# A change to a kernel

A Trainium2 kernel in Tile for eight cores. Each change is traced through the code before it is run; then its result is given, and at the end why.

## The inputs

From the reference program:

~~~python
kernel_name = 'mk_macaron_d1_jaxref_r8_fc11b5'
_drawn_inputs = setup_float32
def setup_float32(seed: int=0):
    np.random.seed(seed)
    _w = jnp.asarray
    def _L0_attn_setup():
        import math
        import jax, jax.numpy as jnp
        import numpy as np
        EMBED_DIM = 128
        NUM_HEADS = 16
        HEAD_DIM = EMBED_DIM // NUM_HEADS
        def _xavier(key, fan_in, fan_out):
            lim = math.sqrt(6.0 / (fan_in + fan_out))
            return jax.random.uniform(key, (fan_out, fan_in), jnp.float32, -lim, lim)
        key = jax.random.key(0)
        kx, kq, kk, kv, ko = jax.random.split(key, 5)
        B, L = (4, 256)
        x = jax.random.normal(kx, (B, L, EMBED_DIM), jnp.float32)
        return {'x': x, 'wq': _xavier(kq, EMBED_DIM, EMBED_DIM), 'bq': jnp.zeros((EMBED_DIM,), jnp.float32), 'wk': _xavier(kk, EMBED_DIM, EMBED_DIM), 'bk': jnp.zeros((EMBED_DIM,), jnp.float32), 'wv': _xavier(kv, EMBED_DIM, EMBED_DIM), 'bv': jnp.zeros((EMBED_DIM,), jnp.float32), 'wo': _xavier(ko, EMBED_DIM, EMBED_DIM), 'bo': jnp.zeros((EMBED_DIM,), jnp.float32)}
    _L0_attn_in = _L0_attn_setup()
    def _L0_ffn_setup():
        import jax, jax.numpy as jnp
        import numpy as np
        EMB = 128
        FF = 4 * EMB
        def _ternary(w):
            scale = jnp.maximum(jnp.mean(jnp.abs(w)), 1e-08)
            w_t = jnp.clip(jnp.round(w / scale), -1.0, 1.0)
            return w + jax.lax.stop_gradient(w_t - w)
        key = jax.random.key(0)
        kx, k1, k2, kb1, kb2 = jax.random.split(key, 5)
        x = jax.random.normal(kx, (4, 256, EMB), dtype=jnp.float32)
        lim1 = 1.0 / np.sqrt(EMB)
        lim2 = 1.0 / np.sqrt(FF)
        W1 = jax.random.uniform(k1, (FF, EMB), jnp.float32, -lim1, lim1)
        b1 = jax.random.uniform(kb1, (FF,), jnp.float32, -lim1, lim1)
        W2 = jax.random.uniform(k2, (EMB, FF), jnp.float32, -lim2, lim2)
        b2 = jax.random.uniform(kb2, (EMB,), jnp.float32, -lim2, lim2)
        return {'x': x, 'W1': W1, 'b1': b1, 'W2': W2, 'b2': b2}
    _L0_ffn_in = _L0_ffn_setup()
    _d = {'L0_attn_x': _L0_attn_in['x'], 'L0_attn_wq': _L0_attn_in['wq'], 'L0_attn_bq': _L0_attn_in['bq'], 'L0_attn_wk': _L0_attn_in['wk'], 'L0_attn_bk': _L0_attn_in['bk'], 'L0_attn_wv': _L0_attn_in['wv'], 'L0_attn_bv': _L0_attn_in['bv'], 'L0_attn_wo': _L0_attn_in['wo'], 'L0_attn_bo': _L0_attn_in['bo'], 'L0_ffn_W1': _L0_ffn_in['W1'], 'L0_ffn_b1': _L0_ffn_in['b1'], 'L0_ffn_W2': _L0_ffn_in['W2'], 'L0_ffn_b2': _L0_ffn_in['b2']}
    _x0 = _d['L0_attn_x']
    _d['L0_attn_x'] = jax.random.normal(jax.random.fold_in(jax.random.key(0), 1), (16, 512, 128), dtype=_x0.dtype)
    del _x0
    return _d
def setup_float32(seed=0):
    import zlib
    import numpy as np
    out = dict(_drawn_inputs(seed))
    spreads = {'L0_attn_bq': (0.0, 0.8),
     'L0_attn_bk': (0.0, 2.0),
     'L0_attn_bv': (0.0, 0.8),
     'L0_attn_bo': (0.0, 2.0)}
    factors = {'L0_attn_wq': 8.0,
     'L0_attn_wk': 8.0,
     'L0_attn_wv': 8.0,
     'L0_attn_wo': 8.0,
     'L0_ffn_b1': 8.0,
     'L0_ffn_b2': 64.0}
    for name, (base, spread) in spreads.items():
        noise = np.random.default_rng([zlib.crc32(name.encode()), seed]).standard_normal(out[name].shape)
        drawn = base * np.exp(spread * noise) if base else spread * noise
        out[name] = jnp.asarray(drawn.astype(out[name].dtype))
    for name, factor in factors.items():
        out[name] = (out[name] * factor).astype(out[name].dtype)
    return out
def setup_inputs():
    return {k: jnp.asarray(v).astype(jnp.bfloat16) for k, v in setup_float32(0).items()}
~~~

## The kernel

This version passes the check below.

~~~python
import concourse.bass as bass
import concourse.tile as tile
from concourse import mybir
from concourse.masks import make_identity
F32 = mybir.dt.float32
F16 = mybir.dt.float16
U32 = mybir.dt.uint32
I32 = mybir.dt.int32
U16 = mybir.dt.uint16
BF16 = mybir.dt.bfloat16
ALU = mybir.AluOpType
ACT = mybir.ActivationFunctionType
AX = mybir.AxisListType
MS = 64.0
SHIFT = 70.0
ZMAX = 1e33
def input_shard_spec():
    return {"L0_attn_x": (("core_a", "core_b", "hbm"), None, None)}
def kernel(tc, ins, outs):
    nc = tc.nc
    x, out = ins["L0_attn_x"], outs[0]
    NB = x.shape[0]
    E = mybir.EngineType
    with (
        tc.tile_pool(name="const", bufs=1) as cp,
        tc.tile_pool(name="work", bufs=2) as wp,
        tc.tile_pool(name="pp", bufs=7) as pp,
        tc.tile_pool(name="psS", bufs=2, space=bass.MemoryType.PSUM) as psS,
        tc.tile_pool(name="psM", bufs=3, space=bass.MemoryType.PSUM) as psM,
        tc.manual_schedule(engines={E.PE, E.Activation, E.DVE, E.Pool}),
    ):
        xin = [cp.tile([128, 4, 128], BF16, name=f"xin{b}") for b in range(NB)]
        xv = [x[b].rearrange("(p c) d -> p c d", c=4) for b in range(NB)]
        w1 = cp.tile([128, 4, 128], BF16, name="w1")
        w2 = cp.tile([128, 512], BF16, name="w2")
        wl = {n: cp.tile([128, 128], BF16, name=n) for n in ("wq", "wk", "wv", "wo")}
        b1b = cp.tile([128, 4], BF16, name="b1b")
        b2b = cp.tile([128, 128], BF16, name="b2b")
        bob = cp.tile([128, 128], BF16, name="bob")
        brow = cp.tile([1, 1, 128], BF16, name="brow")
        bvc = cp.tile([128, 1], BF16, name="bvc")
        nc.scalar.dma_start(out=w1[:], in_=ins["L0_ffn_W1"].rearrange("(p c) d -> p c d", c=4))
        nc.sync.dma_start(out=xin[0][:], in_=xv[0])
        nc.sync.dma_start(out=w2[:], in_=ins["L0_ffn_W2"][:, :])
        nc.scalar.preload_act_table_set("gelu_and_others")
        nc.scalar.dma_start(out=xin[1][:], in_=xv[1])
        nc.sync.dma_start(out=b1b[:], in_=ins["L0_ffn_b1"].rearrange("(p c) -> p c", c=4))
        nc.sync.dma_start(out=b2b[:], in_=ins["L0_ffn_b2"][:].partition_broadcast(128))
        for n in ("wk", "wq", "wv", "wo"):
            nc.sync.dma_start(out=wl[n][:], in_=ins["L0_attn_" + n][:, :])
        nc.sync.dma_start(out=brow[:, 0, :], in_=ins["L0_attn_bq"].rearrange("(o e) -> o e", o=1))
        nc.sync.dma_start(out=bvc[:], in_=ins["L0_attn_bv"].rearrange("(e o) -> e o", o=1))
        nc.sync.dma_start(out=bob[:], in_=ins["L0_attn_bo"][:].partition_broadcast(128))
        wz = cp.tile([128, 512], BF16, name="wz")
        nc.vector.memset(wz[:].bitcast(U32), 0)
        def warm(n, pool=psM):
            pw = pool.tile([128, 512], F32, tag="A" if pool is psM else "S", name="pw")
            for _ in range(n):
                nc.tensor.matmul(out=pw[:], lhsT=wz[:, 0:128], rhs=wz[:], start=True, stop=True)
        idb = cp.tile([128, 128], BF16, name="idb")
        make_identity(nc, idb[:])
        nhalf = cp.tile([128, 4], F32, name="nhalf")
        nc.gpsimd.memset(nhalf[:], -0.5)
        wqk = cp.tile([128, 2, 2, 8, 16], BF16, name="wqk")
        nc.vector.memset(wqk[:].rearrange("p a g j i -> p (a g j i)").bitcast(U32), 0)
        nmax = []
        for i in range(2):
            t = cp.tile([128, 2, 16, 16], BF16, name=f"nmax{i}")
            nc.vector.memset(t[:].rearrange("p a h i -> p (a h i)").bitcast(U32), 0)
            nmax.append(t)
        onesf = cp.tile([128, 128], F32, name="onesf")
        nc.vector.memset(onesf[:], 1.0 / 65536.0)
        c256 = cp.tile([128, 128], BF16, name="c256")
        nc.vector.memset(c256[:], 1.0 / 256.0)
        c128 = cp.tile([128, 128], BF16, name="c128")
        nc.vector.memset(c128[:], 1.0 / 128.0)
        browp = cp.tile([1, 3, 16, 16], F16, name="browp")
        nc.vector.memset(browp[:].rearrange("p a h i -> p (a h i)").bitcast(U32), 0)
        idh = cp.tile([128, 128], F16, name="idh")
        nc.gpsimd.tensor_copy(out=idh[:], in_=idb[:])
        vx = cp.tile([128, NB * 16, 4, 9], F16, name="vx")
        nc.gpsimd.memset(vx[:, :, :, 8:9], 1.0)
        kt = []
        for b in range(NB):
            t = cp.tile([128, 4, 16, 16], F16, name=f"kt{b}")
            nc.gpsimd.memset(t[:].rearrange("p c h i -> p (c h i)").bitcast(U32), 0)
            kt.append(t)
        negm = cp.tile([128, 1], F16, name="negm")
        nc.gpsimd.memset(negm[:], -1.0 / 512.0)
        def stats(st, xs, c):
            nc.vector.bn_stats(out=st[:, c, :], in_=xs[:, c, :])
        def rstd(mv, st, rs, c0, n):
            for c in range(c0, c0 + n):
                nc.vector.bn_aggr(out=mv[:, c, :], in_=st[:, c, :])
            nc.vector.tensor_scalar(out=rs[:, c0 : c0 + n], in0=mv[:, c0 : c0 + n, 1], scalar1=1e-5, scalar2=None, op0=ALU.add)
            nc.gpsimd.tensor_tensor(out=rs[:, c0 : c0 + n], in0=rs[:, c0 : c0 + n], in1=nhalf[:, :n], op=ALU.pow)
        def ln_tiles(n, tag):
            return [wp.tile([128, n, k] if k else [128, n], F32, tag=f"{tag}{nm}", name=nm) for nm, k in (("st", 6), ("mv", 2), ("rs", 0))]
        def ln_stats(xs, n, tag):
            st, mv, rs = ln_tiles(n, tag)
            for c0 in range(0, n, 2):
                stats(st, xs, c0)
                stats(st, xs, c0 + 1)
                rstd(mv, st, rs, c0, 2)
            return mv, rs
        def normalize(xs, n, tag, mv, rs, eng):
            xn = wp.tile([128, n, 128], F16, tag=tag + "xn", name="xn")
            for c in range(n):
                eng.tensor_scalar(out=xn[:, c, :], in0=xs[:, c, :], scalar1=mv[:, c, 0:1], scalar2=rs[:, c : c + 1],
                                  op0=ALU.subtract, op1=ALU.mult)
            return xn
        def turn(xn, n):
            ptt = psM.tile([128, n, 128], F16, tag="A", name="ptt")
            for c in range(n):
                nc.tensor.transpose(ptt[:, c, :], xn[:, c, :], idh[:])
            return ptt
        def ln_apply(xs, n, tag, mv, rs, xT=None):
            ptt = turn(normalize(xs, n, tag, mv, rs, nc.vector), n)
            if xT is None:
                xT = cp.tile([128, n, 128], F16, name=tag + "xT")
            nc.vector.tensor_copy(out=xT[:], in_=ptt[:])
            return xT
        def begin_hidden(n):
            phs = []
            for c0 in (0, 2):
                tile_ = psS.tile([128, 2, 512 if n > 2 else n * 128], F32, tag="S", name="ph")
                ph = tile_[:, :, : n * 128]
                for c in (0, 1) if n > 2 else (slice(0, 2),):
                    chunks = slice(c0, c0 + 2) if n <= 2 else slice(c0 + c, c0 + c + 1)
                    width = 2 if n <= 2 else 1
                    nc.tensor.matmul(out=ph if n <= 2 else ph[:, c : c + 1, :], lhsT=b1T[:],
                                     rhs=idb[0:4, chunks].unsqueeze(2).to_broadcast([4, width, n * 128]), start=True, stop=False)
                phs.append(ph)
            return phs
        def hidden(xT, n, tag, phs=None):
            hs = wp.tile([128, 4, n, 128], F16, tag=tag + "h", name="hs")
            phs = phs or begin_hidden(n)
            for c0 in (0, 2):
                ph = phs[c0 // 2]
                for c in range(2):
                    nc.tensor.matmul(out=ph[:, c, :], lhsT=w1T[:, c0 + c, :], rhs=xT.rearrange("p n t -> p (n t)"), start=False, stop=(c == 1 or n > 2))
                nc.scalar.activation(out=hs[:, c0 : c0 + 2].rearrange("p c n t -> p c (n t)"), in_=ph, func=ACT.Gelu)
                yield hs
        def all_of(gen):
            r = None
            for r in gen:
                pass
            return r
        def project_out(hs, n, py, resid):
            nc.tensor.matmul(out=py[:], lhsT=c256[:], rhs=b2b[:].unsqueeze(1).to_broadcast([128, n, 128]), start=True, stop=False)
            if resid is not None:
                nc.tensor.matmul(out=py[:], lhsT=idb[:], rhs=resid, start=False, stop=False)
            yield
            for c in range(4):
                for t in range(n):
                    nc.tensor.matmul(out=py[:, t, :], lhsT=hs[:, c, t, :], rhs=w2T[:, c, :], start=False, stop=(c == 3 and t == n - 1))
                yield
        wsum = cp.tile([128, 2], F32, name="wsum")
        thr = cp.tile([128, 2], F32, name="thr")
        nthr = cp.tile([128, 2], F32, name="nthr")
        def tern_sum(w, i, name):
            junk = cp.tile([128, 512], BF16, name=name + "j")
            nc.scalar.activation(out=junk[:], in_=w, func=ACT.Abs, accum_out=wsum[:, i : i + 1])
            pm = psM.tile([128, 512], F32, tag="A", name="pm")
            nc.tensor.matmul(out=pm[:, 0:1], lhsT=onesf[:], rhs=wsum[:, i : i + 1], start=True, stop=True)
            return pm
        def tern_cut(w, i, val, name, pm, between=None):
            nc.vector.tensor_scalar(out=thr[:, i : i + 1], in0=pm[:, 0:1], scalar1=1e-8, scalar2=0.5, op0=ALU.max, op1=ALU.mult)
            nc.vector.tensor_scalar(out=nthr[:, i : i + 1], in0=thr[:, i : i + 1], scalar1=-1.0, scalar2=None, op0=ALU.mult)
            pos = cp.tile([128, 512], BF16, name=name + "p")
            nc.vector.tensor_scalar(out=pos[:], in0=w, scalar1=thr[:, i : i + 1], scalar2=val, op0=ALU.is_gt, op1=ALU.mult)
            if between is not None:
                between()
            neg = cp.tile([128, 512], BF16, name=name + "n")
            nc.vector.tensor_scalar(out=neg[:], in0=w, scalar1=nthr[:, i : i + 1], scalar2=val, op0=ALU.is_lt, op1=ALU.mult)
            t = cp.tile([128, 512], BF16, name=name + "t")
            nc.vector.tensor_tensor(out=t[:], in0=pos[:], in1=neg[:], op=ALU.subtract)
            return t
        w1f = w1[:].rearrange("p c d -> p (c d)")
        warm(7)
        mv0, rs0 = ln_stats(xin[0], 4, "l10")
        pm1 = tern_sum(w1f, 0, "t1")
        warm(2)
        pm2 = tern_sum(w2[:], 1, "t2")
        warm(3)
        xn0 = wp.tile([128, 4, 128], F16, tag="l10xn", name="xn")
        nmr = cp.tile([128, 4], F32, name="nmr")
        def apply0(c0):
            nc.vector.scalar_tensor_tensor(out=nmr[:, c0 : c0 + 2], in0=mv0[:, c0 : c0 + 2, 0], scalar=-1.0, in1=rs0[:, c0 : c0 + 2], op0=ALU.mult, op1=ALU.mult)
            for c in range(c0, c0 + 2):
                nc.scalar.activation(out=xn0[:, c, :], in_=xin[0][:, c, :], func=ACT.Identity, scale=rs0[:, c : c + 1], bias=nmr[:, c : c + 1])
        st1, mv1, rs1 = ln_tiles(4, "l11")
        stats(st1, xin[1], 0)
        stats(st1, xin[1], 1)
        apply0(0)
        stats(st1, xin[1], 2)
        stats(st1, xin[1], 3)
        t1 = tern_cut(w1f, 0, 1.0, "t1", pm1, lambda: apply0(2))
        w1T = cp.tile([128, 4, 128], F16, name="w1T")
        pt = psM.tile([128, 4, 128], BF16, tag="A", name="pt1")
        for c in range(4):
            nc.tensor.transpose(pt[:, c, :], t1[:, c * 128 : (c + 1) * 128], idb[:])
        nc.scalar.copy(out=w1T[:], in_=pt[:])
        ptb = psM.tile([4, 128], BF16, tag="A", name="ptb")
        nc.tensor.transpose(ptb[:], b1b[:], idb[:])
        b1T = cp.tile([4, 128], BF16, name="b1T")
        nc.vector.tensor_copy(out=b1T[:], in_=ptb[:])
        ptt = turn(xn0, 4)
        xT1 = [cp.tile([128, 4, 128], F16, name=f"l1{b}xT") for b in range(NB)]
        nc.vector.tensor_copy(out=xT1[0][:], in_=ptt[:])
        rstd(mv1, st1, rs1, 0, 4)
        ids = cp.tile([128, 128], BF16, name="ids")
        nc.gpsimd.tensor_scalar(out=ids[:], in0=idb[:], scalar1=1.0 / MS, scalar2=0.0, op0=ALU.mult, op1=ALU.add)
        one1 = cp.tile([1, 1], F16, name="one1")
        nc.gpsimd.memset(one1[:], 1.0)
        nc.gpsimd.memset(browp[:, 1, :, 8:9], MS)
        nc.gpsimd.memset(browp[:, 2, :, 8:9], -SHIFT / MS)
        nc.gpsimd.tensor_scalar(out=browp[:, 0, :, 0:8], in0=brow[:, 0, :].rearrange("p (h i) -> p h i", h=16),
                                scalar1=0.25, scalar2=0.0, op0=ALU.mult, op1=ALU.add)
        bvb = cp.tile([128, 128], BF16, name="bvb")
        nc.gpsimd.tensor_copy(out=bvb[:], in_=bvc[:].to_broadcast([128, 128]))
        hs0 = all_of(hidden(xT1[0][:], 4, "f"))
        t2 = tern_cut(w2[:], 1, 0.5, "t2", pm2)
        p3 = psM.tile([128, 4, 128], BF16, tag="A", name="pt3")
        for i, n in enumerate(("wq", "wk", "wv", "wo")):
            nc.tensor.transpose(p3[:, i, :], wl[n][:], idb[:])
        py0 = psM.tile([128, 4, 128], F32, tag="po", bufs=1, name="py0")
        out0 = project_out(hs0, 4, py0, xin[0][:])
        next(out0)
        w2T = cp.tile([128, 4, 128], F16, name="w2T")
        pt = psM.tile([128, 4, 128], BF16, tag="A", name="pt2")
        t2v = t2[:].rearrange("d (p c) -> d c p", c=4)
        for c in range(4):
            nc.tensor.transpose(pt[:, c, :], t2v[:, c, :], idb[:])
        xn1 = wp.tile([128, 4, 128], F16, tag="l11xn", name="xn")
        def apply1(c0):
            for c in range(c0, c0 + 2):
                nc.vector.tensor_scalar(out=xn1[:, c, :], in0=xin[1][:, c, :], scalar1=mv1[:, c, 0:1], scalar2=rs1[:, c : c + 1], op0=ALU.subtract, op1=ALU.mult)
        apply1(0)
        nc.vector.tensor_copy(out=w2T[:], in_=pt[:])
        apply1(2)
        next(out0)
        next(out0)
        ptt = turn(xn1, 4)
        nc.vector.tensor_copy(out=xT1[1][:], in_=ptt[:])
        next(out0)
        next(out0)
        hs1 = all_of(hidden(xT1[1][:], 4, "f"))
        pb = psM.tile([128, 512], F32, tag="A", name="pb")
        for i in range(3):
            for g in range(2):
                nc.tensor.matmul(out=pb[:, i * 2 + g : i * 2 + g + 1], lhsT=browp[:, i, g * 8 : g * 8 + 8, :].rearrange("p j i -> p (j i)"),
                                 rhs=one1[:], start=True, stop=True)
        mv, rs = ln_stats(py0, 4, "l20")
        for i in range(2):
            nc.vector.tensor_scalar(
                out=wqk[:, i, :, :, 0:8],
                in0=p3[:, i, :].rearrange("p (g j i) -> p g j i", g=2, j=8),
                scalar1=0.25 if i == 0 else 1.0, scalar2=None, op0=ALU.mult,
            )
        wkvo = cp.tile([128, 3, 128], BF16, name="wkvo")
        nc.vector.tensor_copy(out=wkvo[:], in_=p3[:, 1:4, :])
        bqk = cp.tile([128, 6], F32, name="bqk")
        nc.vector.tensor_copy(out=bqk[:], in_=pb[:, 0:6])
        mask = cp.tile([128, 8], F32, name="mask")
        nc.vector.tensor_reduce(out=mask[:], in_=idb[:].rearrange("p (j i) -> p j i", j=8), axis=AX.X, op=ALU.add)
        nc.scalar.preload_act_table_set("exp_and_others")
        xn = normalize(py0, 4, "l20", mv, rs, nc.vector)
        x1 = [cp.tile([128, 4, 128], F32, name=f"x1_{b}") for b in range(NB)]
        nc.scalar.copy(out=x1[0][:], in_=py0[:])
        py1 = psM.tile([128, 4, 128], F32, tag="A", name="py1")
        all_of(project_out(hs1, 4, py1, xin[1][:]))
        nc.scalar.copy(out=x1[1][:], in_=py1[:])
        kT = [cp.tile([128, 2, 512], F16, name=f"k{b}") for b in range(NB)]
        kBD = cp.tile([128, NB * 16, 512], F16, name="kBD")
        kS = cp.tile([128, NB * 16, 64], F16, name="kS")
        qA = cp.tile([128, NB * 2, 512], F16, name="qA")
        xTs = [cp.tile([128, 4, 128], F16, name=f"xT2{b}") for b in range(NB)]
        xTc = [cp.tile([128, 4, 128], F16, name=f"xTc{b}") for b in range(NB)]
        def center(b, xn, nxh=None):
            pm = psM.tile([128, 512], F32, tag="A", name="pmean")
            for c in range(4):
                nc.tensor.matmul(out=pm[:, 0:1], lhsT=xn[:, c, :], rhs=negm[:], start=(c == 0), stop=(c == 3))
            if nxh is not None:
                nc.vector.tensor_copy(out=nxh[:], in_=pm[:, 0:1])
            nxb = wp.tile([128, 1], F32, tag="nxb", name="nxb")
            nc.vector.tensor_copy(out=nxb[:], in_=pm[:, 0:1])
            return nxb
        def project(b, i, g, on_act):
            dst = (qA[:, 2 * b + g, :], kT[b][:, g, :])[i]
            src = (xTs, xTc)[i][b]
            pq = psM.tile([128, 512], F32, tag="A", name="pq")
            nc.tensor.matmul(out=pq[:], lhsT=wqk[:, i, g].rearrange("p j i -> p (j i)"),
                             rhs=src[:].rearrange("p n t -> p (n t)"), start=True, stop=True)
            bias = bqk[:, i * 2 + g : i * 2 + g + 1]
            if on_act:
                nc.scalar.activation(out=dst, in_=pq[:], func=ACT.Identity, bias=bias)
            else:
                nc.vector.tensor_scalar(out=dst, in0=pq[:], scalar1=bias, scalar2=None, op0=ALU.add)
        def spread(b, h, eng):
            eng.tensor_scalar(out=kBD[:, 16 * b + h, :], in0=kT[b][:, h // 8, :], scalar1=mask[:, h % 8 : h % 8 + 1], scalar2=0.0, op0=ALU.mult, op1=ALU.add)
        def begin_rows(nxh):
            pk = psM.tile([128, 4, 128], F32, tag="A", name="pk")
            nc.tensor.matmul(out=pk[:], lhsT=nxh[:].to_broadcast([128, 128]), rhs=wkvo[:, 0, :].unsqueeze(1).to_broadcast([128, 4, 128]),
                             start=True, stop=False)
            return pk
        def key_rows(b, pk=None):
            src = xTs[b] if pk is not None else xTc[b]
            first = pk is None
            if first:
                pk = psM.tile([128, 4, 128], F32, tag="A", name="pk")
            for c in range(4):
                nc.tensor.matmul(out=pk[:, c, :], lhsT=src[:, c, :], rhs=wkvo[:, 0, :], start=first, stop=first or c == 3)
            return pk[:].rearrange("p c (h i) -> p c h i", h=16)
        def key_squares(b, sq, src, gs, on_act):
            hs_ = slice(8 * gs[0], 8 * gs[-1] + 8)
            if on_act:
                nc.scalar.activation(out=sq[:, :, hs_, :], in_=src[:, :, hs_, :], func=ACT.Square)
                nc.scalar.copy(out=kt[b][:, :, hs_, 0:8], in_=src[:, :, hs_, :])
            else:
                nc.vector.tensor_copy(out=kt[b][:, :, hs_, 0:8], in_=src[:, :, hs_, :])
                nc.gpsimd.tensor_tensor(out=sq[:, :, hs_, :], in0=kt[b][:, :, hs_, 0:8], in1=kt[b][:, :, hs_, 0:8], op=ALU.mult)
        def select(b, sq, gs):
            nh = 8 * len(gs)
            k = kt[b][:, :, 8 * gs[0] : 8 * gs[0] + nh, :]
            n = wp.tile([128, 4, nh], F32, tag=f"n{nh}", name="n")
            nc.vector.tensor_reduce(out=n[:], in_=sq[:, :, 8 * gs[0] : 8 * gs[0] + nh, :], axis=AX.X, op=ALU.add)
            yield
            m = wp.tile([128, 2, nh], U16, tag=f"m{nh}", name="m")
            nc.vector.tensor_tensor(out=m[:], in0=n[:, 2:4], in1=n[:, 0:2], op=ALU.is_gt)
            n2 = wp.tile([128, 2, nh], F32, tag=f"n2{nh}", name="n2")
            nc.vector.tensor_tensor(out=n2[:], in0=n[:, 2:4], in1=n[:, 0:2], op=ALU.max)
            nc.vector.copy_predicated(out=k[:, 0:2, :, 0:8], mask=m[:].unsqueeze(3).to_broadcast([128, 2, nh, 8]), data=k[:, 2:4, :, 0:8])
            yield
            m2 = wp.tile([128, nh], U16, tag=f"m2{nh}", name="m2")
            nc.vector.tensor_tensor(out=m2[:], in0=n2[:, 1], in1=n2[:, 0], op=ALU.is_gt)
            nc.vector.copy_predicated(out=k[:, 0, :, 0:8], mask=m2[:].unsqueeze(2).to_broadcast([128, nh, 8]), data=k[:, 1, :, 0:8])
            yield
            ptt = psM.tile([128, len(gs), 128], F16, tag="A", name="pks")
            for i in range(len(gs)):
                nc.tensor.transpose(ptt[:, i, :], k[:, 0, 8 * i : 8 * i + 8, :].rearrange("p j i -> p (j i)"), idh[:])
            nc.vector.tensor_copy(out=ks[b][:, gs[0] : gs[0] + len(gs), :], in_=ptt[:].rearrange("p g (k o) -> p g k o", o=2)[:, :, :, 0])
            yield
        ks = [cp.tile([128, 2, 64], F16, name=f"ks{b}") for b in range(NB)]
        ready = set()
        def spread_s(b, h, eng):
            ready.add((b, h))
            eng.tensor_scalar(out=kS[:, 16 * b + h, :], in0=ks[b][:, h // 8, :], scalar1=mask[:, h % 8 : h % 8 + 1], scalar2=0.0, op0=ALU.mult, op1=ALU.add)
        def values(b, on_act):
            pv = psM.tile([128, 4, 128], F32, tag="A", name="pv")
            for c in range(4):
                nc.tensor.matmul(out=pv[:, c, :], lhsT=xTs[b][:, c, :], rhs=wkvo[:, 1, :], start=True, stop=True)
            for c in range(4):
                src = pv[:, c].rearrange("p (h i) -> p h i", h=16)
                dst = vx[:, 16 * b : 16 * b + 16, c, 0:8]
                if on_act:
                    nc.scalar.copy(out=dst, in_=src)
                else:
                    nc.vector.tensor_copy(out=dst, in_=src)
        units = [(0, 0, 2), (0, 2, 2), (1, 0, 2), (1, 2, 1), (1, 3, 1)]
        LAST = units[-1]
        items = [(u, tuple(range(h, h + 2 // u[2]))) for u in units for h in range(0, 16, 2 // u[2])]
        qBt, pos_, Ps = {}, {}, {}
        x2 = {u: cp.tile([128, u[2], 128], F32, name=f"x2{i}") for i, u in enumerate(units)}
        xT3t = [cp.tile([128, 4, 128], F16, name=f"xT3{b}") for b in range(NB)]
        xT3 = {(b, c0, n): xT3t[b][:, c0 : c0 + n, :] for b, c0, n in units}
        zmax = cp.tile([128, len(units)], F32, name="zmax")
        def search(u, h, w):
            b, c0, n = u
            nm = nmax[units.index(u) % 2]
            for qc in range(n):
                c = c0 + qc
                pa = psM.tile([128, w, 64], F32, tag="A", name="pa")
                nc.tensor.matmul(out=pa[:], lhsT=qA[:, 2 * b + h // 8, c * 128 : c * 128 + 128], rhs=kS[:, 16 * b + h : 16 * b + h + w, :], start=True, stop=True)
                nc.vector.tensor_reduce(out=nm[:, qc, h : h + w, 8], in_=pa[:], axis=AX.X, op=ALU.max, negate=True)
        def shifted(u, g, heads):
            b, c0, n = u
            nm = nmax[units.index(u) % 2]
            pq = psM.tile([128, n * 128], F32, tag="A", name="pqB")
            for qc in range(n):
                nc.tensor.matmul(out=pq[:, qc * 128 : qc * 128 + 128], lhsT=nm[:, qc, 8 * g : 8 * g + 8, :].rearrange("p j i -> p (j i)"),
                                 rhs=ids[:], start=True, stop=True)
            t = wp.tile([128, n * 128], F16, tag="qB", bufs=4, name="qB")
            nc.vector.scalar_tensor_tensor(out=t[:], in0=pq[:], scalar=bqk[:, 4 + g : 5 + g], in1=qA[:, 2 * b + g, c0 * 128 : (c0 + n) * 128],
                                           op0=ALU.add, op1=ALU.add)
            for h in heads:
                qBt[u, h] = t
        def scores(u, hs_):
            b, c0, n = u
            s = psS.tile([128, len(hs_), 4, n * 128], F32, tag="S", name="s")
            for i, h in enumerate(hs_):
                for kc in range(4):
                    nc.tensor.matmul(out=s[:, i, kc, :], lhsT=kBD[:, 16 * b + h, kc * 128 : kc * 128 + 128], rhs=qBt[u, h][:], start=True, stop=True)
            P = pp.tile([128, len(hs_), 4, n * 128], BF16, tag="P", name="P")
            nc.scalar.activation(out=P[:], in_=s[:], func=ACT.Exp)
            for i, h in enumerate(hs_):
                Ps[u, h] = P[:, i]
        def weigh(u, hs_):
            b, c0, n = u
            if hs_[0] == 0:
                pos_[u] = psM.tile([128, n, 16, 9], F32, tag="po", bufs=1, name="po")
            for h in hs_:
                for qc in range(n):
                    for kc in range(4):
                        nc.tensor.matmul(out=pos_[u][:, qc, h, :], lhsT=Ps[u, h][:, kc, qc * 128 : qc * 128 + 128],
                                         rhs=vx[:, 16 * b + h, kc, :], start=(kc == 0), stop=(kc == 3))
        def finish(u, po, check, lnt=None):
            b, c0, n = u
            i = units.index(u)
            rz = wp.tile([128, n, 16], F32, tag="rz", name="rz")
            nc.vector.reciprocal(out=rz[:], in_=po[:, :, :, 8])
            on = wp.tile([128, n, 16, 8], F16, tag="on", name="on")
            nc.vector.tensor_tensor(out=on[:], in0=po[:, :, :, 0:8], in1=rz[:].unsqueeze(3).to_broadcast([128, n, 16, 8]), op=ALU.mult)
            if check:
                nc.vector.tensor_reduce(out=zmax[:, i : i + 1], in_=po[:, :, :, 8], axis=AX.XY, op=ALU.max)
            yield
            if i < 2:
                yield
            ptt = psM.tile([128, n, 128], F16, tag="A", name="pot")
            for qc in range(n):
                nc.tensor.transpose(ptt[:, qc, :], on[:, qc].rearrange("p h i -> p (h i)"), idh[:])
            oT = wp.tile([128, n, 128], F16, tag="oT", name="oT")
            nc.vector.tensor_copy(out=oT[:], in_=ptt[:])
            yield
            pz = psM.tile([128, n, 128], F32, tag="A", name="pz")
            for qc in range(n):
                nc.tensor.matmul(out=pz[:, qc, :], lhsT=oT[:, qc, :], rhs=wkvo[:, 2, :], start=True, stop=True)
            nc.vector.tensor_tensor(out=x2[u][:], in0=pz[:], in1=x1[b][:, c0 : c0 + n, :], op=ALU.add)
            if lnt is None:
                yield
            st, mv, rs = lnt or ln_tiles(n, "l3")
            for c in range(n):
                stats(st, x2[u], c)
            rstd(mv, st, rs, 0, n)
            yield
            if lnt is None:
                if i < 2:
                    yield
                    yield
                yield
                yield from apply3(u, mv, rs)
        def apply3(u, mv, rs):
            xn = normalize(x2[u], u[2], "l3", mv, rs, nc.vector)
            yield
            ptt = turn(xn, u[2])
            nc.vector.tensor_copy(out=xT3[u], in_=ptt[:])
        def prepare(b, xn):
            ptt = turn(xn, 4)
            nc.vector.tensor_copy(out=xTs[b][:], in_=ptt[:])
            yield
            nxb = center(b, xn)
            yield
            nc.vector.tensor_scalar(out=xTc[b][:], in0=xTs[b][:], scalar1=nxb[:, 0:1], scalar2=None, op0=ALU.add)
            yield
            sq = wp.tile([128, 4, 16, 8], F32, tag="sq", name="sq")
            key_squares(b, sq, key_rows(b), (0, 1), False)
            yield
            project(b, 1, 0, False)
            yield
            later = list(range(16))
            def key():
                if later:
                    spread(b, later.pop(0), nc.gpsimd)
            t = select(b, sq, (0, 1))
            next(t)
            key()
            yield
            project(b, 1, 1, True)
            key()
            yield
            next(t)
            next(t)
            key()
            yield
            key()
            yield
            next(t)
            key()
            yield
            project(b, 0, 0, False)
            for h in range(4):
                spread_s(b, h, nc.gpsimd)
            yield
            for h in range(4, 8):
                spread_s(b, h, nc.gpsimd)
            key()
            yield
            key()
            yield
            project(b, 0, 1, False)
            key()
            yield
            small = list(range(8, 16))
            while small or later:
                for h in small[:2]:
                    spread_s(b, h, nc.gpsimd)
                del small[:2]
                key()
                yield
                if len(later) == 4:
                    values(b, False)
        nm2 = cp.tile([128, 4, 8, 16], BF16, name="nm2")
        nc.gpsimd.memset(nm2[:].rearrange("p c h i -> p (c h i)").bitcast(U32), 0)
        def redo(us, lnt):
            pall = cp.tile([128, NB * 16, 4, 9], F32, name="pall")
            qs = cp.tile([128, 512], F16, name="qs")
            qc_ = cp.tile([128, 512], F16, name="qc_")
            kc_ = cp.tile([128, 512], F16, name="kc_")
            vc = cp.tile([128, 4, 9], F16, name="vc")
            mx = cp.tile([128, 4], BF16, name="mx")
            Pr = cp.tile([128, 4, 512], BF16, name="Pr")
            bs = sorted({u[0] for u in us})
            with tc.For_i(2 * bs[0], 2 * bs[-1] + 2, 1) as bg:
                nc.vector.tensor_copy(out=qc_[:], in_=qA[:, bass.ds(bg, 1), :].rearrange("p o k -> p (o k)"))
                with tc.For_i(0, 8, 1) as j:
                    nc.vector.tensor_copy(out=kc_[:], in_=kBD[:, bass.ds(bg * 8 + j, 1), :].rearrange("p o k -> p (o k)"))
                    for qc in range(4):
                        pa = psM.tile([128, 512], F32, tag="A", name="ra")
                        nc.tensor.matmul(out=pa[:], lhsT=qc_[:, qc * 128 : qc * 128 + 128], rhs=kc_[:], start=True, stop=True)
                        nc.vector.tensor_reduce(out=mx[:, qc : qc + 1], in_=pa[:], axis=AX.X, op=ALU.max, negate=True)
                    nc.vector.tensor_copy(out=nm2[:, :, bass.ds(j, 1), 8], in_=mx[:].unsqueeze(2))
                pq = psM.tile([128, 512], F32, tag="A", name="rqB")
                for qc in range(4):
                    nc.tensor.matmul(out=pq[:, qc * 128 : qc * 128 + 128], lhsT=nm2[:, qc].rearrange("p j i -> p (j i)"),
                                     rhs=ids[:], start=True, stop=True)
                nc.vector.tensor_tensor(out=qs[:], in0=pq[:], in1=qc_[:], op=ALU.add)
                with tc.For_i(0, 8, 1) as j:
                    nc.vector.tensor_copy(out=kc_[:], in_=kBD[:, bass.ds(bg * 8 + j, 1), :].rearrange("p o k -> p (o k)"))
                    nc.vector.tensor_copy(out=vc[:], in_=vx[:, bass.ds(bg * 8 + j, 1), :, :].rearrange("p o c i -> p (o c) i"))
                    for half in range(2):
                        s = psS.tile([128, 2, 512], F32, tag="S", name="rs")
                        for i in range(2):
                            kc = half * 2 + i
                            nc.tensor.matmul(out=s[:, i, :], lhsT=kc_[:, kc * 128 : kc * 128 + 128], rhs=qs[:], start=True, stop=True)
                        nc.scalar.activation(out=Pr[:, half * 2 : half * 2 + 2, :], in_=s[:], func=ACT.Exp)
                    po = psM.tile([128, 4, 9], F32, tag="A", name="rpo")
                    for qc in range(4):
                        for kc in range(4):
                            nc.tensor.matmul(out=po[:, qc, :], lhsT=Pr[:, kc, qc * 128 : qc * 128 + 128], rhs=vc[:, kc, :],
                                             start=(kc == 0), stop=(kc == 3))
                    nc.vector.tensor_copy(out=pall[:, bass.ds(bg * 8 + j, 1), :, :].rearrange("p o c i -> p (o c) i"), in_=po[:])
            for b, c0, n in us:
                all_of(finish((b, c0, n), pall[:, 16 * b : 16 * b + 16, c0 : c0 + n, :].rearrange("p h c i -> p c h i"), False, lnt))
        def flagged(i, n):
            big = wp.tile([128, n], F32, tag=f"big{i}", name="big")
            nc.vector.tensor_scalar(out=big[:], in0=zmax[:, i : i + n], scalar1=ZMAX, scalar2=None, op0=ALU.is_gt)
            yield
            pf = psM.tile([128, 512], F32, tag="A", name="pf")
            nc.tensor.matmul(out=pf[0:1, 0:n], lhsT=one_col[:], rhs=big[:], start=True, stop=True)
            flag = wp.tile([1, 1], I32, tag=f"flag{i}", name="flag")
            nc.vector.tensor_reduce(out=flag[:], in_=pf[0:1, 0:n], axis=AX.X, op=ALU.max)
            flags[i] = flag
            yield
        flags = {}
        def guard(flag, us, table, lnt=None):
            v = nc.values_load(flag[0:1, 0:1], skip_runtime_bounds_check_because="only compared with zero")
            with tc.If(v > 0, preferred_fallthrough_block=False):
                redo(us, lnt)
                nc.scalar.preload_act_table_set(table)
        one_col = cp.tile([128, 1], F32, name="one_col")
        nc.gpsimd.memset(one_col[:], 1.0)
        ptt = turn(xn, 4)
        nxh = cp.tile([128, 1], F16, name="nxh")
        nxb = center(0, xn, nxh)
        pk = begin_rows(nxh)
        warm(1, psS)
        nc.vector.tensor_copy(out=xTs[0][:], in_=ptt[:])
        nc.vector.tensor_scalar(out=xTc[0][:], in0=xTs[0][:], scalar1=nxb[:, 0:1], scalar2=None, op0=ALU.add)
        st, mv, rs = ln_tiles(4, "l21")
        for c in range(4):
            stats(st, x1[1], c)
        sq0 = wp.tile([128, 4, 16, 8], F32, tag="sq", name="sq")
        src = key_rows(0, pk)
        key_squares(0, sq0, src, (0,), True)
        project(0, 0, 0, True)
        project(0, 1, 0, True)
        key_squares(0, sq0, src, (1,), True)
        warm(4, psS)
        sel = select(0, sq0, (0,))
        next(sel)
        next(sel)
        next(sel)
        rstd(mv, st, rs, 0, 4)
        next(sel)
        project(0, 1, 1, True)
        project(0, 0, 1, True)
        for h in range(8):
            spread_s(0, h, nc.vector if h < 4 else nc.gpsimd)
        spread(0, 0, nc.vector)
        spread(0, 1, nc.vector)
        plan = []
        for u, hs_ in [(units[0], range(8, 16))] + [(u, range(g * 8, g * 8 + 8)) for u in units[1:] for g in range(2)]:
            w = 4
            for h in hs_[::w]:
                plan.append((search, (u, h, w), w * u[2] // 2))
            plan.append((shifted, (u, hs_[0] // 8, hs_), 0))
        nxt = 8
        def ahead():
            nonlocal nxt
            fn, args, n = plan.pop(0)
            fn(*args)
            nxt += n
        def target(k):
            return k + 11
        search(units[0], 0, 2)
        values(0, True)
        warm(1, psS)
        shifted(units[0], 0, (0, 1))
        search(units[0], 2, 2)
        for h in range(2, 8):
            spread(0, h, nc.gpsimd)
        xn = wp.tile([128, 4, 128], F16, tag="l21xn", name="xn")
        def apply2(c0):
            for c in range(c0, c0 + 2):
                nc.gpsimd.tensor_scalar(out=xn[:, c, :], in0=x1[1][:, c, :], scalar1=mv[:, c, 0:1], scalar2=rs[:, c : c + 1], op0=ALU.subtract, op1=ALU.mult)
        apply2(0)
        sel = select(0, sq0, (1,))
        def steps(n):
            for _ in range(n):
                next(sel)
        wob = cp.tile([128, 128], F32, name="wob")
        def constant():
            pz = psM.tile([128, 128], F32, tag="A", name="pz")
            nc.tensor.matmul(out=pz[:], lhsT=c128[:], rhs=bob[:], start=True, stop=False)
            nc.tensor.matmul(out=pz[:], lhsT=bvb[:], rhs=wkvo[:, 2, :], start=False, stop=True)
            nc.scalar.copy(out=wob[:], in_=pz[:])
        start = {
            7: [constant],
            0: [lambda: shifted(units[0], 0, (2, 3)), lambda: steps(3)],
            1: [lambda: search(units[0], 4, 4)],
            3: [lambda: steps(1), lambda: shifted(units[0], 0, range(4, 8))],
        }
        background = [prepare(1, xn)]
        ov = out.rearrange("(r b) (p c) d -> b p r c d", b=NB, c=4)
        def mine(b, c0, n, py, us):
            m = cp.tile([128, n, 128], BF16, name=f"mine{b}{c0}")
            for u in us:
                part = slice(u[1] - c0, u[1] - c0 + u[2])
                nc.vector.tensor_tensor(out=m[:, part, :], in0=py[:, part, :], in1=x2[u][:], op=ALU.add)
            return b, c0, n, m
        def send(b, c0, n, m):
            every = cp.tile([128, 8, n * 128], BF16, name=f"every{b}{c0}")
            with tc.collective(replica_groups=[list(range(8))], shared_outs=[every[:]], sems=1) as cc:
                (recv,) = cc.sems
                cc.remote_dma_broadcast_einops(every[:], m[:].rearrange("p n d -> p (n d)"), remote_sem=recv, repeat="R p f -> S p R f")
                cc.wait_inc(recv, 16, acquire=[every[:]])
            nc.sync.dma_start(out=ov[b][:, :, c0 : c0 + n, :], in_=every[:].rearrange("p r (c d) -> p r c d", c=n))
        def second(t):
            f = flagged(0, 2)
            yield
            next(f)
            next(t)
            yield
            next(f)
            for _ in t:
                yield
            guard(flags[0], units[:2], "exp_and_others")
            nc.scalar.preload_act_table_set("gelu_and_others")
            py = psM.tile([128, 4, 128], F32, tag="A", name="py")
            h = hidden(xT3t[0][:], 4, "f")
            o = project_out(next(h), 4, py, None)
            next(h)
            nc.scalar.preload_act_table_set("exp_and_others")
            for _ in range(3):
                next(o)
            yield
            next(o)
            next(o)
            m = mine(0, 0, 4, py, units[:2])
            yield
            yield
            send(*m)
        def third(t):
            f = flagged(2, 2)
            next(f)
            next(t)
            yield
            next(f)
            for _ in t:
                yield
        waiting = []
        hold = 0
        for k, (u, h) in enumerate(items):
            scores(u, h)
            waiting.append((u, h))
            for f in start.get(k, ()):
                f()
            if k == 8:
                for b in range(NB):
                    nc.gpsimd.tensor_tensor(out=x1[b][:], in0=x1[b][:], in1=wob[:].unsqueeze(1).to_broadcast([128, 4, 128]), op=ALU.add)
            if k == 3:
                for h in range(8, 16):
                    spread_s(0, h, nc.vector if h < 12 else nc.gpsimd)
                apply2(2)
                for h in range(8, 16):
                    spread(0, h, nc.gpsimd)
            if k > 3 and plan and nxt <= target(k):
                fn, (u2, h2, w2), n2 = plan[0]
                if fn is shifted or (u2[0], h2 + w2 - 1) in ready:
                    ahead()
            for t in background[:2] if k > 7 else ():
                try:
                    next(t)
                except StopIteration:
                    background.remove(t)
            if hold:
                hold -= 1
                continue
            for _ in range(2):
                if len(waiting) > 2:
                    pu, ph = waiting.pop(0)
                    weigh(pu, ph)
                    if ph[-1] == 15:
                        t = finish(pu, pos_[pu], True)
                        next(t)
                        background.insert(0, second(t) if pu == units[1] else third(t) if pu == units[3] else t)
                        hold = 2
                        break
        for t in background:
            all_of(t)
        nc.scalar.preload_act_table_set("gelu_and_others")
        guard(flags[2], units[2:4], "gelu_and_others")
        phs = begin_hidden(3)
        for pu, ph in waiting:
            weigh(pu, ph)
        hs = all_of(hidden(xT3t[1][:, 0:3, :], 3, "f2", phs))
        lnt = ln_tiles(1, "l4")
        t = finish(LAST, pos_[LAST], True, lnt)
        next(t)
        next(t)
        f = flagged(4, 1)
        next(f)
        next(t)
        next(f)
        py = psM.tile([128, 3, 128], F32, tag="po", bufs=1, name="py")
        all_of(project_out(hs, 3, py, None))
        guard(flags[4], [LAST], "gelu_and_others", lnt)
        phs = begin_hidden(1)
        all_of(apply3(LAST, *lnt[1:]))
        every = cp.tile([128, 8, 2, 128], BF16, name="every12")
        every0 = cp.tile([128, 8, 256], BF16, name="every10")
        with tc.collective(replica_groups=[list(range(8))], shared_outs=[every0[:], every[:]], sems=3) as cc:
            m = mine(1, 0, 2, py[:, 0:2, :], units[2:3])[3]
            cc.remote_dma_broadcast_einops(every0[:], m[:].rearrange("p n d -> p (n d)"), remote_sem=cc.sems[0], repeat="R p f -> S p R f")
            m = mine(1, 2, 1, py[:, 2:3, :], units[3:4])[3]
            cc.remote_dma_broadcast_einops(every[:, :, 0, :], m[:, 0, :], remote_sem=cc.sems[1], repeat="R p f -> S p R f")
            hs = all_of(hidden(xT3[LAST], 1, "f3", phs))
            py = psM.tile([128, 1, 128], F32, tag="A", name="py")
            all_of(project_out(hs, 1, py, None))
            m = mine(1, 3, 1, py, [LAST])[3]
            cc.wait_inc(cc.sems[0], 16, acquire=[every0[:]])
            nc.sync.dma_start(out=ov[1][:, :, 0:2, :], in_=every0[:].rearrange("p r (c d) -> p r c d", c=2))
            cc.remote_dma_broadcast_einops(every[:, :, 1, :], m[:, 0, :], remote_sem=cc.sems[2], repeat="R p f -> S p R f")
            cc.wait_inc(cc.sems[1], 16, acquire=[every[:, :, 0, :]])
            cc.wait_inc(cc.sems[2], 16, acquire=[every[:, :, 1, :]])
        nc.sync.dma_start(out=ov[1][:, :, 2:4, :], in_=every[:])
~~~

## The check

Each version is built for the chip and then run in the instruction-level simulator with its race detector on. The run must end, and the outputs must be finite and agree with the reference within bounds. A version can fail by a data race, a semaphore race, a deadlock, NaN or inf, wrong values, a read of memory that it has not written, or a refusal by the build. The simulator fills memory that was never written with NaN and refuses most reads of bytes that still belong to an earlier tile. Tile gives a tile its slot at its first write; tiles of one tag take their slots in the order in which the code first writes them, while other ready work may be reordered; a deadlock over slots is found when the kernel is built.

## Change 1, to the kernel above

~~~diff
--- before.py
+++ after.py
@@ -121,25 +121,31 @@
             nc.vector.tensor_copy(out=xT[:], in_=ptt[:])
             return xT
         def begin_hidden(n):
-            phs = []
-            for c0 in (0, 2):
-                tile_ = psS.tile([128, 2, 512 if n > 2 else n * 128], F32, tag="S", name="ph")
-                ph = tile_[:, :, : n * 128]
-                for c in (0, 1) if n > 2 else (slice(0, 2),):
-                    chunks = slice(c0, c0 + 2) if n <= 2 else slice(c0 + c, c0 + c + 1)
-                    width = 2 if n <= 2 else 1
-                    nc.tensor.matmul(out=ph if n <= 2 else ph[:, c : c + 1, :], lhsT=b1T[:],
-                                     rhs=idb[0:4, chunks].unsqueeze(2).to_broadcast([4, width, n * 128]), start=True, stop=False)
-                phs.append(ph)
-            return phs
+            return [begin_pair(n, c0) for c0 in (0, 2)]
+        def begin_pair(n, c0):
+            pair = psS.tile([128, 2, 512 if n > 2 else n * 128], F32, tag="S", name="ph")
+            ph = pair[:, :, : n * 128]
+            w = 1 if n > 2 else 2
+            for c in range(0, 2, w):
+                nc.tensor.matmul(out=ph[:, c : c + w, :], lhsT=b1T[:], rhs=idb[0:4, c0 + c : c0 + c + w].unsqueeze(2).to_broadcast([4, w, n * 128]),
+                                 start=True, stop=False)
+            return ph
         def hidden(xT, n, tag, phs=None):
             hs = wp.tile([128, 4, n, 128], F16, tag=tag + "h", name="hs")
-            phs = phs or begin_hidden(n)
             for c0 in (0, 2):
-                ph = phs[c0 // 2]
+                ph = phs[c0 // 2] if phs else begin_pair(n, c0)
                 for c in range(2):
                     nc.tensor.matmul(out=ph[:, c, :], lhsT=w1T[:, c0 + c, :], rhs=xT.rearrange("p n t -> p (n t)"), start=False, stop=(c == 1 or n > 2))
                 nc.scalar.activation(out=hs[:, c0 : c0 + 2].rearrange("p c n t -> p c (n t)"), in_=ph, func=ACT.Gelu)
+                yield hs
+        def hidden_b(xT, n, tag):
+            hs = wp.tile([128, 4, n, 128], F16, tag=tag + "h", name="hs")
+            for c0 in (0, 2):
+                ph = psS.tile([128, 2, n * 128], F32, tag="S", name="ph")
+                for c in range(2):
+                    nc.tensor.matmul(out=ph[:, c, :], lhsT=w1T[:, c0 + c, :], rhs=xT.rearrange("p n t -> p (n t)"), start=True, stop=True)
+                for c in range(2):
+                    nc.scalar.activation(out=hs[:, c0 + c].rearrange("p n t -> p (n t)"), in_=ph[:, c, :], func=ACT.Gelu, bias=b1f[:, c0 + c : c0 + c + 1])
                 yield hs
         def all_of(gen):
             r = None
@@ -183,6 +189,8 @@
         warm(2)
         pm2 = tern_sum(w2[:], 1, "t2")
         warm(3)
+        b1f = cp.tile([128, 4], F32, name="b1f")
+        nc.gpsimd.tensor_copy(out=b1f[:], in_=b1b[:])
         xn0 = wp.tile([128, 4, 128], F16, tag="l10xn", name="xn")
         nmr = cp.tile([128, 4], F32, name="nmr")
         def apply0(c0):
@@ -201,10 +209,6 @@
         for c in range(4):
             nc.tensor.transpose(pt[:, c, :], t1[:, c * 128 : (c + 1) * 128], idb[:])
         nc.scalar.copy(out=w1T[:], in_=pt[:])
-        ptb = psM.tile([4, 128], BF16, tag="A", name="ptb")
-        nc.tensor.transpose(ptb[:], b1b[:], idb[:])
-        b1T = cp.tile([4, 128], BF16, name="b1T")
-        nc.vector.tensor_copy(out=b1T[:], in_=ptb[:])
         ptt = turn(xn0, 4)
         xT1 = [cp.tile([128, 4, 128], F16, name=f"l1{b}xT") for b in range(NB)]
         nc.vector.tensor_copy(out=xT1[0][:], in_=ptt[:])
@@ -219,7 +223,7 @@
                                 scalar1=0.25, scalar2=0.0, op0=ALU.mult, op1=ALU.add)
         bvb = cp.tile([128, 128], BF16, name="bvb")
         nc.gpsimd.tensor_copy(out=bvb[:], in_=bvc[:].to_broadcast([128, 128]))
-        hs0 = all_of(hidden(xT1[0][:], 4, "f"))
+        hs0 = all_of(hidden_b(xT1[0][:], 4, "f"))
         t2 = tern_cut(w2[:], 1, 0.5, "t2", pm2)
         p3 = psM.tile([128, 4, 128], BF16, tag="A", name="pt3")
         for i, n in enumerate(("wq", "wk", "wv", "wo")):
@@ -245,12 +249,15 @@
         nc.vector.tensor_copy(out=xT1[1][:], in_=ptt[:])
         next(out0)
         next(out0)
-        hs1 = all_of(hidden(xT1[1][:], 4, "f"))
+        hs1 = all_of(hidden_b(xT1[1][:], 4, "f"))
         pb = psM.tile([128, 512], F32, tag="A", name="pb")
         for i in range(3):
             for g in range(2):
                 nc.tensor.matmul(out=pb[:, i * 2 + g : i * 2 + g + 1], lhsT=browp[:, i, g * 8 : g * 8 + 8, :].rearrange("p j i -> p (j i)"),
                                  rhs=one1[:], start=True, stop=True)
+        ptb = psM.tile([4, 128], BF16, tag="A", name="ptb")
+        nc.tensor.transpose(ptb[:], b1b[:], idb[:])
+        b1T = cp.tile([4, 128], BF16, name="b1T")
         mv, rs = ln_stats(py0, 4, "l20")
         for i in range(2):
             nc.vector.tensor_scalar(
@@ -264,6 +271,7 @@
         nc.vector.tensor_copy(out=bqk[:], in_=pb[:, 0:6])
         mask = cp.tile([128, 8], F32, name="mask")
         nc.vector.tensor_reduce(out=mask[:], in_=idb[:].rearrange("p (j i) -> p j i", j=8), axis=AX.X, op=ALU.add)
+        nc.vector.tensor_copy(out=b1T[:], in_=ptb[:])
         nc.scalar.preload_act_table_set("exp_and_others")
         xn = normalize(py0, 4, "l20", mv, rs, nc.vector)
         x1 = [cp.tile([128, 4, 128], F32, name=f"x1_{b}") for b in range(NB)]
@@ -654,6 +662,7 @@
             next(f)
             for _ in t:
                 yield
+            warm(2)
             guard(flags[0], units[:2], "exp_and_others")
             nc.scalar.preload_act_table_set("gelu_and_others")
             py = psM.tile([128, 4, 128], F32, tag="A", name="py")
@@ -719,14 +728,13 @@
         for t in background:
             all_of(t)
         nc.scalar.preload_act_table_set("gelu_and_others")
-        guard(flags[2], units[2:4], "gelu_and_others")
-        phs = begin_hidden(3)
         for pu, ph in waiting:
             weigh(pu, ph)
-        hs = all_of(hidden(xT3t[1][:, 0:3, :], 3, "f2", phs))
         lnt = ln_tiles(1, "l4")
         t = finish(LAST, pos_[LAST], True, lnt)
         next(t)
+        guard(flags[2], units[2:4], "gelu_and_others")
+        hs = all_of(hidden(xT3t[1][:, 0:3, :], 3, "f2"))
         next(t)
         f = flagged(4, 1)
         next(f)
@@ -736,7 +744,6 @@
         all_of(project_out(hs, 3, py, None))
         guard(flags[4], [LAST], "gelu_and_others", lnt)
         phs = begin_hidden(1)
-        all_of(apply3(LAST, *lnt[1:]))
         every = cp.tile([128, 8, 2, 128], BF16, name="every12")
         every0 = cp.tile([128, 8, 256], BF16, name="every10")
         with tc.collective(replica_groups=[list(range(8))], shared_outs=[every0[:], every[:]], sems=3) as cc:
@@ -744,6 +751,7 @@
             cc.remote_dma_broadcast_einops(every0[:], m[:].rearrange("p n d -> p (n d)"), remote_sem=cc.sems[0], repeat="R p f -> S p R f")
             m = mine(1, 2, 1, py[:, 2:3, :], units[3:4])[3]
             cc.remote_dma_broadcast_einops(every[:, :, 0, :], m[:, 0, :], remote_sem=cc.sems[1], repeat="R p f -> S p R f")
+            all_of(apply3(LAST, *lnt[1:]))
             hs = all_of(hidden(xT3[LAST], 1, "f3", phs))
             py = psM.tile([128, 1, 128], F32, tag="A", name="py")
             all_of(project_out(hs, 1, py, None))
~~~

### Trace

1. Hunks in the diff's order.
- `begin_hidden` becomes a list of `begin_pair(n, c0)` calls: tag "S" in psS, operands b1T and idb.
- `hidden` opens each pair lazily when `phs` is absent.
- `hidden_b` is new: tag "S", no bias matmul, one Gelu per chunk with `bias=b1f[...]`.
- `b1f` [128,4] F32 is copied from b1b on gpsimd.
- The `ptb`/`b1T` block moves from before the first hidden layer to after the pb matmuls, and its copy goes after `mask`.
- hs0 and hs1 use `hidden_b`.
- `warm(2)` is added before the first guard: tag "A".
- `guard(flags[2], ...)` moves behind the last weigh calls and the first step of `finish(LAST)`; `phs = begin_hidden(3)` goes.
- `apply3(LAST)` moves into the collective, after the second broadcast.

2. Does `begin_pair` write the same elements? For n=4, w=1: c=0 and c=1 each write [128,1,512], one bank, with `idb[0:4, c0+c : c0+c+1]`. For n=3, 384 columns of each 512-wide bank. For n=1, w=2: one matmul over [128,2,128], 256 columns of one bank. The start flag falls once per bank, and the following w1T matmuls use `start=False`. With n=1, both c matmuls share the bank whose bits the single start cleared and set, so both accumulate. The old slices were identical.

3. Lazy pairs in `second`. The first `next(h)` opens pair 0, runs two matmuls and a Gelu; the second `next(h)` does pair 1. Both precede the exp preload and every `next(o)` that reads hs. Two S slots of 2 banks serve scores and pairs in program order, and each pair's reader is issued before the next pair opens, so no slot has to be freed by a later-issued instruction.

4. `hidden_b` values. `w1` is loaded "(p c) d", so column p of `w1T[:, c, :]` is row 4p+c of W1. b1b is "(p c)", so b1f[p,c] is b1[4p+c]. The output partition is p, and the activation adds b1f[:, c0+c]. The old form was b1T[c,p] picked by a one-hot row, the same number. Gelu is func(scale*in+bias), and the Trainium skill's ScalarE page allows a per-partition [128,1] bias pointer. Each chunk is 512 fp32, a whole bank, with start and stop true. hs[:, c0+c] is [128,4,128], flattened to 512. Shapes agree.

5. Who writes b1f before its read? `nc.gpsimd.tensor_copy(out=b1f[:], in_=b1b[:])` precedes hs0 in the code, SBUF to SBUF, legal for GpSimd; b1b comes from the sync DMA. Tile orders DMA to copy to activation. The Pool neighbours are the pow operations of ln_stats before and later pow calls after; none feeds the b1b load, so no cycle.

6. Who reads b1T before its new write? hs0 and hs1 no longer touch it. The next users are `hidden` in `second` (inside the main loop), f2 and `begin_hidden(1)`, all after the copy behind `mask`. The python name is bound before those calls.

7. Slots of tag "A" (3) around ptb. Tiles in order: p3, pt2, ptt (xn1), pb, ptb. pt2 is freed by the w2T copy, ptt by the xT1[1] copy, both issued earlier on DVE. So p3, pb and ptb fill all three. Between ptb's transpose and its DVE copy, is another A tile needed? ln_stats reads py0 (tag "po"); wqk, wkvo, bqk and mask read only p3, pb and idb. The next A tile is py1, after the copy. It fits.

8. `warm(2)` in `second`: pw is written by matmuls and never read. Are A tiles held there? pf was reduced within `next(f)`; prepare and search finish their A tiles within a step; py is opened after the guard. A slot comes free.

9. The moved guard. Live across it: `on` of LAST, whose transposes come at the second `next(t)`; rz is already consumed; pos_[LAST] is fully read by the reciprocal, the multiply and the zmax reduction, all issued. redo runs finish for (1,0,2) and (1,2,1), each taking an `on` of the same tag with bufs=2. Could this deadlock? LAST holds one slot; the first redo unit takes the other, whose transposes are issued inside the same If; the second redo unit then needs a slot. Slots come from a free pool, so the one released by the first unit's transposes serves. A strict rotation would instead choose LAST's slot, whose reader stands behind the If, and would not build. The scheduling described allocates from the free pool, and in-If reuse already occurs for tag "A" (six tiles in two finishes, three slots).

10. Other tags inside that redo: oT, l3 tiles, l3xn have no earlier holder with a pending reader, since the background was drained. lnt "l4" has its own tag. psS has no open pair now, so "rs" has both slots. PE order: weigh, then redo, then f2. Pr, pall and the rest are const tiles used in this manner by all guards.

11. flags[2] was produced in `third`. redo rewrites x2 and xT3 of units 2 and 3 before `hidden(xT3t[1][:, 0:3, :], ...)`. zmax column 4 is not read by flags[2]. The gelu table is loaded before and reloaded in the If; finish(LAST) uses no ScalarE instruction, and all Exp calls of `scores` precede the preload.

12. py with tag "po" (1 slot) follows pos_[LAST], whose readers are all issued. `lnt` for LAST is unchanged in order: next(t), f, next(t), f.

13. `apply3(LAST)` in the collective. Its inputs x2[LAST], mv and rs are written before or in the flags[4] guard. It writes xT3t[1][:, 3, :], read by f3 right after. Its ptt is an A tile; no A tile is held, and phs holds both S slots until f3 reads them. DVE and PE work already stood in that block, and m tiles have distinct names. The semaphores and waits keep their order.

14. Weighing. Values, banks and semaphores close. The riskiest new access is the second `on` allocated in the guard while LAST's `on` is still held; the free-pool allocation together with the first redo unit's own transposes closes it. New space is 32 bytes per partition. The forecast is a pass, with a slot deadlock at build as the remaining risk.

Verdict before the run: it passes the check (chance of passing: 84 in 100).

### Result

The version deadlocked.

~~~text
concourse.bass_interp.DeadlockException: Deadlock detected!
Tile on_2283 (needed by I-2188, BassTileConditionalBlock from kernel.py::565) is waiting for a slot of tag 'on' (without tag= or offset=, a tile's tag is its name) of pool 'work' (bufs=2); only 1 of that tag's slots is held (by on_2178), but this control-flow block can't start until as many are free as its body uses.
If the tiles on a line above must be live at the same time, raise bufs= for their tag or give some of them another tag.
Core 0, ins I-2336, InstMatmult from kernel.py::130 deadlocked waiting for instruction I-2188, BassTileConditionalBlock from kernel.py::565 to start in instruction I-2336
Core 0, ins I-2336, InstMatmult from kernel.py::130 deadlocked waiting for instruction I-2260, InstMatmult from kernel.py::542 to start in instruction I-2336
Core 0, ins I-2337, InstMatmult from kernel.py::130 deadlocked waiting for instruction I-2260, InstMatmult from kernel.py::542 to start in instruction I-2337
Core 0, ins I-2337, InstMatmult from kernel.py::130 deadlocked waiting for instruction I-2336, InstMatmult from kernel.py::130 to start in instruction I-2337
Core 0, ins I-2338, InstMatmult from kernel.py::138 deadlocked waiting for instruction I-2309, InstTensorCopy from kernel.py::454 to complete in instruction I-2338
Core 0, ins I-2338, InstMatmult from kernel.py::138 deadlocked waiting for instruction I-2332, InstTensorCopy from kernel.py::454 to complete in instruction I-2338
Core 0, ins I-2338, InstMatmult from kernel.py::138 deadlocked waiting for instruction I-2336, InstMatmult from kernel.py::130 to start in instruction I-2338
Core 0, ins I-2338, InstMatmult from kernel.py::138 deadlocked waiting for instruction I-2337, InstMatmult from kernel.py::130 to start in instruction I-2338
Core 0, ins I-2338, InstMatmult from kernel.py::138 deadlocked waiting for instruction I-2260, InstMatmult from kernel.py::542 to start in instruction I-2338
[cut]
~~~

## Trying a fix

The message says that the block of `guard(flags[2], units[2:4], ...)` cannot start: tile on_2283 needs tag 'on' of pool 'work' (bufs=2), on_2178 holds one slot, and the block starts only when as many are free as its body uses. `redo` runs `finish` for (1, 0, 2) and (1, 2, 1), hence two `on` tiles. The moved guard stands after LAST's first `next(t)`, which writes `on`, and before the second, which transposes it. One slot is free, two are required. Step 9 let the second redo unit reuse the first's slot inside the If, but entry demands both. The printed matmul waits follow from that block; the rest is cut. LAST's `on` needs a slot outside those two. A tag of its own supplies it and keeps the guard's new place; moving the guard back would undo that part.

~~~diff
--- before.py
+++ after.py
@@ -418,5 +418,5 @@
             rz = wp.tile([128, n, 16], F32, tag="rz", name="rz")
             nc.vector.reciprocal(out=rz[:], in_=po[:, :, :, 8])
-            on = wp.tile([128, n, 16, 8], F16, tag="on", name="on")
+            on = wp.tile([128, n, 16, 8], F16, tag="on4" if u == LAST else "on", name="on")
             nc.vector.tensor_tensor(out=on[:], in0=po[:, :, :, 0:8], in1=rz[:].unsqueeze(3).to_broadcast([128, n, 16, 8]), op=ALU.mult)
             if check:
~~~

With tag "on4", LAST's tile leaves both "on" slots free when the guard must start. The guard on flags[4] runs after LAST's transposes, so its own "on4" tile also fits. The tag adds 2 slots of 256 bytes, 512 bytes per partition. Tags "rz", "A", "S", "po" and the "l3" tiles have no reader waiting behind the moved guard. The remaining risk is a fault elsewhere in the change that the deadlock hid; that risk looks small. Chance of passing: 88 in 100.

The patched version passed the check.

The pass confirms that a tag of LAST's own lets the moved guard start. It does not show whether the second slot of "on4" is needed, and the patched version was not run on a chip. The patch cures the fault: LAST's tile no longer counts against the guard's slots. It gives up 512 bytes per partition and no part of the change. `bufs=3` on tag "on" is another place to mend, by the message's own count; it was not run.

## Why change 1 failed

The deciding rule comes from the message: a control-flow block starts only when all the slots that its body uses for tiles first written in it are free at once. A tile whose last reader stands behind the block on an engine in program order, here PE under `tc.manual_schedule`, keeps its slot until the block is past. Before the change the guard preceded LAST's `finish`, so no tile of tag "on" was held in this way. The build stops while ordering instructions, so no program exists.

The trace in hindsight. Step 9 went wrong. It found the very place, then closed it with "Slots come from a free pool, so the one released by the first unit's transposes serves". That assumed slots granted one by one inside the If. Its comparison with tag "A" proves nothing, because no "A" tile was held across the guard by a reader behind it. The rival that it set up, strict rotation, was not the rule either.

The printed code already gave the counts. An If is scheduled as one unit, so a holder whose reader lies behind the block must be charged against it. Step 14 named the right access but repeated the same closing argument. The other slot counts, in steps 7 and 10, stand: the patched version leaves those tags alone and passes.

To carry over. When a control-flow block comes to stand between the first write of a tile and its last reader, as here between two steps of a suspended generator, add for each pool tag the slots its body uses to those held by tiles that the body does not use and whose last reader comes after the block, and compare the sum with `bufs`; reuse inside the body does not lower the body's demand while two slots exist for two tiles.
